# A change to a kernel

A Trainium2 kernel in raw Bass. Each change is traced through the code before it is run; then its result is given, and at the end why.

## The inputs

From the reference program:

~~~python
kernel_name = 'mk_conv_seq_d1_conv_nhwc128_r4_9134ee'
~~~

The reference program's inputs, by name, type and shape:

~~~text
x: float32 [8, 16, 128, 32]
L0_conv_g1: float32 [32]
L0_conv_b1: float32 [32]
L0_conv_qkv_w: float32 [32, 96]
L0_conv_qkv_b: float32 [96]
L0_conv_rpb: float32 [441, 4]
L0_conv_proj_w: float32 [32, 32]
L0_conv_proj_b: float32 [32]
L0_conv_g2: float32 [32]
L0_conv_b2: float32 [32]
L0_conv_fc1_w: float32 [32, 128]
L0_conv_fc1_b: float32 [128]
L0_conv_fc2_w: float32 [128, 32]
L0_conv_fc2_b: float32 [32]
~~~

## The kernel

This version passes the check below. Parts that the changes do not touch are left out, as marked.

~~~python
from contextlib import ExitStack
import concourse.bass as bass
from concourse import mybir
B, H, W, C = 8, 16, 128, 32
HEADS, HD = 4, 8
WH, WW, SHIFT = 4, 32, 2
TOK = WH * WW
GW = W // WW
NG = H // WH
WPI = GW * NG
F = 4 * C
IMG = WPI * C
SCALE = HD ** -0.5
EPS = 1e-5
SLOT_PARTS = ((0, 0, 0, 1, 2, 1), (2, 1, 0, 0, 0, 1))
HIGH, MID, LOW = 0, 1, 2
AUX = 6
NBUF = 3
ROW = GW * 2 * NG * TOK
PAIRS = B * WPI // 2
# ... lines 21 to 38 stand in the diff
        def sb(name, shape, dt=fp32):
            return ctx.enter_context(nc.sbuf_tensor(name, shape, dt))
        def sem(name):
            return ctx.enter_context(nc.semaphore(name))
        def two(name):
            return [sem(name + "0"), sem(name + "1")]
        X = sb("X", [128, B * IMG])
        par = sb("par", [128, NPCOL])
        def P(name):
            lo, hi = PCOL[name]
            return par[:, lo:hi]
# ... lines 50 to 56 left out
        wv = sb("wv_s", [128, 128])
        w1 = sb("w1_s", [128, F])
# ... lines 59 to 61 left out
        pb = sb("pb_full", [128, C])
# ... lines 63 to 79 left out
        yT = sb("yT", [128, 2, 512])
        yT2 = sb("yT2", [128, B, 512])
        va = sb("va", [128, 2, 16 + WPI * HEADS * 32])
# ... lines 83 to 89 stand in the diff
        m_tok = sb("m_tok", [128, 512])
        xT = sb("xT", [128, 512])
        res = sb("res", [128, 2, IMG])
        hT = [t[:, 2, :].bitcast(fp32) for t in (q_rows, k_rows)]
        def psum(name, cols):
            return ctx.enter_context(nc.psum_tensor(name, [128, cols], fp32))
# ... lines 96 to 102 stand in the diff
            return ps2 if j in (1, 3) else ps1
        def mlp_home(m, lo):
            return (pav, pch)[m % 2] if m < B - 1 else (Q1 if lo else Q0)
        d_x = [sem(f"d_x{b}") for b in range(B)]
        d_par, d_reli, d_relj = two("d_par"), sem("d_reli"), sem("d_relj")
        d_relraw, d_relscr = sem("d_relraw"), sem("d_relscr")
        d_aux = [sem(f"d_aux{i}") for i in range(NBUF)]
        d_scr = [sem("d_scr_hi"), sem("d_scr_mid"), sem("d_scr_lo")]
        d_first, d_aux_first = sem("d_first"), sem("d_aux_first")
        sel_zero, sel_ready, sel_done = sem("sel_zero"), sem("sel_ready"), sem("sel_done")
        q_first, k_first, k_last, lo_first = sem("q_first"), sem("k_first"), sem("k_last"), sem("lo_first")
        d_qk = [sem(f"d_qk{i}") for i in range(NBUF)]
        d_m = two("d_m")
        d_out = two("d_out")
        zero_q = [sem(f"zero_q{i}") for i in range(NBUF)]
        zero_k = [sem(f"zero_k{i}") for i in range(NBUF)]
        zero_ready, va_ready, half_ready = sem("zero_ready"), sem("va_ready"), sem("half_ready")
        w_ready, b_ps, b_ready, pb_ps, pb_ready = (sem("w_ready"), sem("b_ps"), sem("b_ready"), sem("pb_ps"),
                                                   sem("pb_ready"))
        ident_ready, reli_ready = sem("ident_ready"), sem("reli_ready")
        relj_hi, relj_rest, relj_mid, relj_low = sem("relj_hi"), sem("relj_rest"), sem("relj_mid"), sem("relj_low")
        sum_done, mean_done, xc_done, sq_done = two("sum_done"), two("mean_done"), two("xc_done"), two("sq_done")
        vsum_done, var_done, rstd_done, yn_done = two("vsum_done"), two("var_done"), two("rstd_done"), two("yn_done")
        yTp_done = two("yTp_done")
        yT_done, yT2_done, xpb_done, xmb_done = sem("yT_done"), sem("yT2_done"), sem("xpb_done"), sem("xmb_done")
        qk_done, hi_done, rest_done = sem("qk_done"), sem("hi_done"), sem("rest_done")
        mid_done, lo_done, vp_done, va_done = sem("mid_done"), sem("lo_done"), sem("vp_done"), sem("va_done")
        s1_done, max_done, mT_done = sem("s1_done"), sem("max_done"), sem("mT_done")
# ... lines 131 to 136 stand in the diff
        mtok_done, res_done, xT_done = sem("mtok_done"), sem("res_done"), sem("xT_done")
        rel_raw, rel_rest = prob[:, 2, 0:512], prob[:, 3, 0:512]
        block = ctx.enter_context(nc.Block())
        def after(eng, s, count):
            if count > 0:
                eng.wait_ge(s, count)
        def first_norm(n):
            return (1, 0) if n == 1 else (0, max(n - 1, 0))
        def second_norm(m):
            return 1, m + 1
        def img(b):
            return X[:, b * IMG:(b + 1) * IMG]
        def per_window(t):
            return t.rearrange("p (n c) -> p n c", c=C)
# ... lines 151 to 154 left out
        def gather_first(eng, part, qk):
            eng.wait_ge(d_scr[part], 16)
            eng.wait_ge((zero_q, zero_k)[qk][0], 1)
            for s in range(6):
                if SLOT_PARTS[qk][s] == part:
                    dst = (q_rows, k_rows)[qk][s:128:8, 0, :].rearrange("p (a n) -> p a n", n=512)
                    src = scratch[0, part].rearrange("u a k e n -> k e (u a) n")[qk]
                    eng.dma_start(dst[:, 4:8], src[:, 4:8]).then_inc(d_first, 16)
        def window_rows(P_, hh, wi):
            at = ((P_ % PPI // 2 * 2 + hh) * NG + 2 * (P_ % 2) + wi) * TOK
# ... lines 165 to 167 left out
        def gather(eng, n, part, qk):
            eng.wait_ge(d_scr[part], 16 * (n + 1))
            if n >= NBUF:
                eng.wait_ge(s2_done, PPI * (n - NBUF + 1))
            else:
                eng.wait_ge((zero_q, zero_k)[qk][n], 1)
            for s in range(6):
                if SLOT_PARTS[qk][s] == part:
                    dst = (q_rows, k_rows)[qk][s:128:8, n % NBUF, :].rearrange("p (a n) -> p a n", n=512)
                    src = scratch[n % 2, part].rearrange("u a k e n -> k e (u a) n")[qk]
                    eng.dma_start(dst, src).then_inc(d_qk[n % NBUF], 16)
# ... lines 179 to 185 left out
        def first_scores(p, place):
            if place == "end":
                return () if p in (5, 6) else range(p + LEAD + (p > 6), min(p + LEAD + 1 + (p > 6), PAIRS))
            return {(5, "scores"): (9,), (6, "bias"): (10,), (7, "values"): (11,)}.get((p, place), ())
        def first_maxima(p):
            return [j for place in ("values", "bias", "scores", "end") for j in first_scores(p, place)]
# ... lines 192 to 197 stand in the diff
            return p in (2, 4)
        @block.sync
        def _(sp):
            sp.dma_start(img(0), x[:, 0:IMG]).then_inc(d_x[0], 16)
            sp.dma_start(img(1), x[:, IMG:2 * IMG]).then_inc(d_x[1], 16)
            sp.dma_start(par[:, PSPLIT:], params[:, PSPLIT:]).then_inc(d_par[1], 16)
            sp.dma_start(prob[:, 2, 0:512], rel_j_in).then_inc(d_relraw, 16)
            sp.dma_start(img(2), x[:, 2 * IMG:3 * IMG]).then_inc(d_x[2], 16)
            sp.dma_start(prob[:, 0, 0:512], rel_i_in).then_inc(d_reli, 16)
            sp.dma_start(aux_first[:].bitcast(fp32),
                         aux_in.rearrange("k j n -> (k j) n")[:, 0:ROW // 4].rearrange("r (a n) -> a r n", n=256)) \
                .then_inc(d_aux_first, 16)
            def aux_rows(i):
                lo = 0 if i else ROW // 2
                sp.wait_ge(zero_q[i], 1)
                sp.dma_start(q_rows[AUX:128:8, i, lo:].bitcast(fp32), aux_in[0, :, lo // 2:]).then_inc(d_aux[i], 16)
                sp.wait_ge(zero_k[i], 1)
                sp.dma_start(k_rows[AUX:128:8, i, lo:].bitcast(fp32), aux_in[1, :, lo // 2:]).then_inc(d_aux[i], 16)
# ... lines 216 to 218 left out
            for part in range(3):
                sp.wait_ge((relj_hi, relj_mid, relj_low)[part], 1)
                sp.dma_start(rel_scratch[part].rearrange("j c n -> c j n"), rel_parts[:, part, :]).then_inc(d_relscr, 16)
            def scatter(n, part):
# ... lines 223 to 226 left out
                sp.wait_ge((hi_done, mid_done, lo_done)[part], low_parts(n, 1) if part == LOW else 2 * n + 2)
                sp.dma_start(scratch[n % 2, part].rearrange("u a k e n -> (a k e) u n"),
                             parts[:, n % 2, part, :, :]).then_inc(d_scr[part], 16)
            def clear_max(n):
                sp.wait_ge(s2_done, PPI * (n - NBUF + 1))
                dst = q_rows[AUX:128:32, n % NBUF, :].bitcast(fp32)
                sp.dma_start(dst, aux_in[0, 0:1, :].to_broadcast([4, ROW // 2])).then_inc(d_qk[n % NBUF], 16)
            def send_max(k):
                b, wx = k // GW, k % GW
# ... lines 236 to 241 stand in the diff
                             parts[:, 0, part, 1, :]).then_inc(d_scr[part], 16)
            scatter_first(HIGH)
            sp.wait_ge(d_relscr, 48)
            sp.dma_start(rel_j[0:96].rearrange("p c e h n -> p (c e h n)"),
                         rel_scratch.rearrange("a j c n -> (a j) (c n)")).then_inc(d_relj, 16)
# ... lines 247 to 252 left out
            for p in range(FIRST, PAIRS):
                b, s = p // PPI, p % PPI
# ... lines 255 to 261 left out
                if p == 0:
                    scatter(1, LOW)
                    gather(sp, 1, HIGH, 1)
# ... lines 265 to 270 stand in the diff
                    sp.dma_start(img(b + 4), x[:, (b + 4) * IMG:(b + 5) * IMG]).then_inc(d_x[b + 4], 16)
                if 2 <= n < B:
                    if s == 3:
# ... lines 274 to 298 left out
        def _(pool):
# ... lines 300 to 311 left out
            for qk in range(2):
                lo = PCOL["id3"][0] + 16 * qk
                for part in range(4):
                    at = [i for i in range(7) if (SLOT_PARTS[qk] + (3,))[i] == part]
# ... lines 316 to 319 left out
            def mean_of(t):
                i, seq = t
                pool.wait_ge(sum_done[i], seq + 1)
                after(pool, xc_done[i], seq)
                pool.tensor_scalar(mean[:, i, :], ssum[:, i, :], 1.0 / C, None, ALU.mult).then_inc(mean_done[i], 1)
            def variance_of(t):
                i, seq = t
                pool.wait_ge(vsum_done[i], seq + 1)
                after(pool, rstd_done[i], seq)
                pool.tensor_scalar(var[:, i, :], vsum[:, i, :], 1.0 / C, EPS, ALU.mult, ALU.add).then_inc(var_done[i], 1)
            def center(t, n):
                i, seq = t
                pool.wait_ge(mean_done[i], seq + 1)
                after(pool, yn_done[i], seq)
                pool.tensor_tensor(per_window(xc[:, i, :]), per_window(img(n)),
                                   mean[:, i, :].unsqueeze(2).to_broadcast([128, WPI, C]),
                                   ALU.subtract).then_inc(xc_done[i], 1)
            def power(t):
                i, seq = t
                pool.wait_ge(var_done[i], seq + 1)
                after(pool, yn_done[i], seq)
                pool.tensor_tensor(rstd[:, i, :], var[:, i, :], neghalf[:], ALU.pow).then_inc(rstd_done[i], 1)
            def scale(t):
                i, seq = t
                pool.wait_ge(rstd_done[i], seq + 1)
                pool.wait_ge(xc_done[i], seq + 1)
                if i == 1 and seq:
                    after(pool, yT2_done, seq - 1)
                else:
                    after(pool, yTp_done[i], seq)
                pool.tensor_tensor(per_window(yn[:, i, :]), per_window(xc[:, i, :]),
                                   rstd[:, i, :].unsqueeze(2).to_broadcast([128, WPI, C]),
                                   ALU.mult).then_inc(yn_done[i], 1)
# ... lines 353 to 358 left out
            def square(t):
                i, seq = t
                pool.wait_ge(xc_done[i], seq + 1)
                pool.wait_ge(vsum_done[i], seq)
                pool.tensor_tensor(sq[:, i, :], xc[:, i, :], xc[:, i, :], ALU.mult).then_inc(sq_done[i], 1)
# ... lines 364 to 367 left out
            def add_proj_bias(b):
                pool.wait_ge(pb_ready, 1)
                pool.wait_ge(xc_done[first_norm(b)[0]], first_norm(b)[1] + 1)
                pool.tensor_tensor(per_window(img(b)), per_window(img(b)),
                                   pb[:].unsqueeze(1).to_broadcast([128, WPI, C]), ALU.add).then_inc(xpb_done, 1)
            def add_mlp_bias(m):
                pool.wait_ge(xc_done[1], m + 2)
                pool.tensor_tensor(per_window(img(m)), per_window(img(m)),
                                   P("fc2b").unsqueeze(1).to_broadcast([128, WPI, C]), ALU.add).then_inc(xmb_done, 1)
            power(first_norm(0))
            power(first_norm(1))
            pool.wait_ge(yn_done[1], 1)
            center(first_norm(2), 2)
# ... lines 381 to 383 left out
            power(first_norm(2))
            scale(first_norm(2))
# ... lines 386 to 389 left out
            values_home(1)
            for p in range(0, PAIRS + 1):
                b, s = p // PPI, p % PPI
# ... lines 393 to 402 stand in the diff
                if s == 2 and n < B:
# ... lines 404 to 422 stand in the diff
            power(second_norm(B - 1))
            scale(second_norm(B - 1))
            add_mlp_bias(B - 1)
        @block.vector
        def _(dve):
            dve.memset(zero[:], 0.0).then_inc(zero_ready, 1)
            dve.memset(k_rows[:, 0, ROW // 2:].bitcast(fp32), 0.0).then_inc(zero_k[0], 1)
            def sums(t, n):
                i, seq = t
                after(dve, xc_done[i], seq)
                dve.tensor_reduce(ssum[:, i, :], per_window(img(n)), AX.X, ALU.add).then_inc(sum_done[i], 1)
            def means(t, n):
                i, seq = t
                sums(t, n)
                dve.wait_ge(sum_done[i], seq + 1)
                dve.tensor_scalar(mean[:, i, :], ssum[:, i, :], 1.0 / C, None, ALU.mult).then_inc(mean_done[i], 1)
            def square_sums(t):
                i, seq = t
                dve.wait_ge(sq_done[i], seq + 1)
                after(dve, rstd_done[i], seq)
                dve.tensor_reduce(vsum[:, i, :], per_window(sq[:, i, :]), AX.X, ALU.add).then_inc(vsum_done[i], 1)
            def variances(t):
# ... lines 445 to 447 left out
                dve.tensor_scalar(var[:, i, :], vsum[:, i, :], 1.0 / C, EPS, ALU.mult, ALU.add).then_inc(var_done[i], 1)
            def center(t, n):
                i, seq = t
                dve.wait_ge(mean_done[i], seq + 1)
                after(dve, yn_done[i], seq)
                dve.tensor_tensor(per_window(xc[:, i, :]), per_window(img(n)),
                                  mean[:, i, :].unsqueeze(2).to_broadcast([128, WPI, C]),
                                  ALU.subtract).then_inc(xc_done[i], 1)
            def scale(t):
                i, seq = t
                if i == 1 and seq:
                    after(dve, yT2_done, seq - 1)
                dve.wait_ge(rstd_done[i], seq + 1)
                dve.tensor_tensor(per_window(yn[:, i, :]), per_window(xc[:, i, :]),
                                  rstd[:, i, :].unsqueeze(2).to_broadcast([128, WPI, C]),
                                  ALU.mult).then_inc(yn_done[i], 1)
            def remainder(n, i, src):
# ... lines 465 to 470 left out
                dve.scalar_tensor_tensor(rest[:, u, :], src, qk_bias[:], parts[:, n % 2, HIGH, u, :],
                                         ALU.add, ALU.subtract).then_inc(rest_done, 1)
            def row_max(j):
                k = j // 2
                dve.wait_ge(s1_done, j + 1)
                if j % 2 == 0:
                    after(dve, mT_done, k - 1)
# ... lines 478 to 498 stand in the diff
                after(dve, res_done, m)
                dve.transpose(m_tok[:, lo:hi], mlp_home(m, lo)[:, lo:hi]).then_inc(mtok_done, 1)
            def add_residual(m, lo=0, hi=512):
                dve.wait_ge(mtok_done, m + 1 + lo // 256)
                dve.wait_ge(xmb_done, m + 1)
                after(dve, d_out[m % 2], 16 * (m // 2))
                dve.tensor_tensor(res[:, m % 2, lo:hi], m_tok[:, lo:hi], img(m)[:, lo:hi], ALU.add).then_inc(res_done, 1)
            def channels_second(m):
                i, seq = second_norm(m)
                dve.wait_ge(yn_done[i], seq + 1)
                dve.transpose(yT2[:, m, :], yn[:, i, :]).then_inc(yT2_done, 1)
            def square(t):
                i, seq = t
                dve.wait_ge(xc_done[i], seq + 1)
                after(dve, vsum_done[i], seq)
                dve.tensor_tensor(sq[:, i, :], xc[:, i, :], xc[:, i, :], ALU.mult).then_inc(sq_done[i], 1)
# ... lines 515 to 518 left out
            dve.tensor_tensor(wqk_c[:], P("wqk"), P("colscale"), ALU.mult).then_inc(w_ready, 1)
            dve.wait_ge(w_ready, 1)
            dve.tensor_scalar(wqk[:], wqk_c[:], P("g1"), None, ALU.mult).then_inc(w_ready, 1)
# ... lines 522 to 533 left out
            dve.tensor_copy(b1wide[:], P("b1").to_broadcast([128, 128])).then_inc(w_ready, 1)
            dve.tensor_scalar(wv[:], P("wv"), P("g1"), None, ALU.mult).then_inc(w_ready, 1)
            dve.tensor_scalar(w1[:], P("w1"), P("g2"), None, ALU.mult).then_inc(w_ready, 1)
# ... lines 537 to 545 left out
            dve.tensor_scalar(v_bias[:], Q0[:, 0:128], P("vb"), None, ALU.add).then_inc(b_ready, 1)
# ... lines 547 to 550 left out
            dve.tensor_tensor(f_bias[:], Q0[:, 128:129], P("fc1b"), ALU.add).then_inc(b_ready, 1)
            dve.wait_ge(pb_ps, 1)
            dve.tensor_tensor(pb[:], Q0[:, 256:256 + C], P("pb"), ALU.add).then_inc(pb_ready, 1)
# ... lines 554 to 556 left out
            dve.tensor_copy(k_rows[:, 0, 1024:1536], pch[:]).then_inc(k_first, 1)
# ... lines 558 to 560 left out
            row_max(2)
            row_max(3)
            remainder(1, 0, pav[:])
# ... lines 564 to 596 stand in the diff
                    row_max(j)
                if s == 4 and b == B - 1:
                    dve.wait_ge(x2_done, 2 * b)
                    means(second_norm(b - 1), b - 1)
                    center(second_norm(b - 1), b - 1)
                    square(second_norm(b - 1))
                    variances(second_norm(b - 1))
            add_attention(OCTETS - 2)
            channels_second(B - 2)
            copy_oT(OCTETS - 1)
            normalize(OCTETS - 1)
            copy_onT(OCTETS - 1)
            mlp_tokens(0)
            add_attention(OCTETS - 1)
            dve.wait_ge(x2_done, OCTETS)
# ... lines 612 to 631 left out
        def _(act):
            def square(t):
                i, seq = t
                act.wait_ge(xc_done[i], seq + 1)
                after(act, vsum_done[i], seq)
                act.activation(sq[:, i, :], xc[:, i, :], ACT.Square).then_inc(sq_done[i], 1)
            def copy_yT(n, src):
# ... lines 639 to 641 left out
                act.activation(yT[:, n % 2, :], src, ACT.Copy).then_inc(yT_done, 1)
# ... lines 643 to 647 left out
            def middle_part(n, i):
                act.wait_ge(rest_done, 2 * n + i + 1)
                after(act, d_scr[MID], 16 * (n - 1))
                act.activation(parts[:, n % 2, MID, slot(n, i), :], rest[:, slot(n, i), :], ACT.Copy).then_inc(mid_done, 1)
            def values(n):
# ... lines 653 to 655 left out
                src = pq[:].rearrange("p (u x) -> p u x", u=2)[:, :, 0:256].rearrange("p u (i c) -> p u i c", c=HD)
                act.activation(dst, src, ACT.Copy).then_inc(va_done, 1)
            def max_rows(k):
                act.wait_ge(mT_done, k + 1)
                after(act, d_m[k % 2], 16 * (k // 2))
                act.activation(m_rows[:, k % 2, :], Q1[0:32, 0:TOK], ACT.Copy).then_inc(mrow_done, 1)
# ... lines 662 to 670 left out
            act.dma_start(par[:, 0:PSPLIT], params[:, 0:PSPLIT]).then_inc(d_par[0], 16)
            act.wait_ge(zero_ready, 1)
            act.activation(k_rows[:, 1, :].bitcast(fp32), zero[:].to_broadcast([128, ROW // 2]),
                           ACT.Copy).then_inc(zero_k[1], 1)
            act.activation(q_rows[:, 1, :].bitcast(fp32), zero[:].to_broadcast([128, ROW // 2]),
                           ACT.Copy).then_inc(zero_q[1], 1)
            square(first_norm(0))
            act.wait_ge(d_par[0], 16)
            act.activation(ident_b[:], P("ident"), ACT.Copy).then_inc(ident_ready, 1)
            square(first_norm(1))
            act.wait_ge(d_par[1], 16)
            act.activation(id3_b[:], P("id3"), ACT.Copy).then_inc(ident_ready, 1)
            act.wait_ge(d_relraw, 16)
            act.activation(rel_parts[:, HIGH, :], rel_raw, ACT.Copy).then_inc(relj_hi, 1)
            copy_yT(0, Q0)
            act.wait_ge(relj_rest, 1)
            act.activation(rel_parts[:, MID, :], rel_rest, ACT.Copy).then_inc(relj_mid, 1)
            act.wait_ge(d_reli, 16)
            act.activation(rel_i[:].rearrange("p e h n -> p (e h n)"), prob[:, 0, 0:512],
                           ACT.Copy).then_inc(reli_ready, 1)
# ... lines 691 to 697 left out
            act.activation(q_rows[:, 0, 0:1024], ps1[:], ACT.Copy).then_inc(q_first, 1)
            act.wait_ge(sel_done, 2)
            act.activation(k_rows[:, 0, 1536:2048], pav[:], ACT.Copy).then_inc(k_last, 1)
            act.activation(q_rows[:, 0, 1024:2048], pq[:], ACT.Copy).then_inc(q_first, 1)
            square(first_norm(2))
            gather_first(act, MID, 0)
            gather_first(act, MID, 1)
            for p in range(FIRST, PAIRS):
                b, s = p // PPI, p % PPI
                n = b + 2
                if p >= 0 and n < B:
                    if s == 0:
                        copy_yT(n, Q1 if b else Q0)
                    if s == 1:
# ... lines 712 to 721 stand in the diff
                        act.wait_ge(va_ready, 4)
                    values(b + 1)
# ... lines 724 to 737 stand in the diff
                    middle_part(n, s // 2)
                if p == -1:
                    act.wait_ge(va_ready, 2)
                    values(0)
                    high_part(1, 0, pav[:])
                    high_part(1, 1, pch[:])
                    middle_part(1, 0)
# ... lines 745 to 752 stand in the diff
                    gelu(m, 1)
            act.wait_ge(fc1_done, 2 * B)
            for lo in (0, 256):
                dst = hT[(B - 1) % 2][:, 1024:2048].rearrange("p (w n) -> p w n", n=512)[:, :, lo:lo + 256]
                src = FC1[(2 * B - 1) % 3][:].rearrange("p (w n) -> p w n", n=512)[:, :, lo:lo + 256]
                act.activation(dst, src, ACT.Gelu, bias=f_bias[:]).then_inc(gelu_done, 1)
        @block.tensor
        def _(pe):
            def transpose_first(n, dst):
                i, seq = first_norm(n)
                pe.wait_ge(yn_done[i], seq + 1)
                for g in range(NG):
                    mm = pe.transpose(dst[:, 128 * g:128 * (g + 1)], yn[:, i, 128 * g:128 * (g + 1)], P("ident"))
# ... lines 766 to 779 stand in the diff
                        at = 128 * g + 64 * c
                        for u in range(2):
                            rows = slice(64 * u, 64 * (u + 1))
                            mm = pe.matmul((Q1, Q0)[u][64 * c:64 * (c + 1), 64 * g:64 * (g + 1)],
                                           yT[rows, n % 2, at:at + 64], wv[rows, rows], start=True, stop=True)
                mm.then_inc(vp_done, 1)
            def transpose_max(k):
                pe.wait_ge(mmid_done, k + 1)
                if k:
                    pe.wait_ge(mrow_done, k)
                    pe.wait_ge(va_done, min((2 * k + 1) // PPI + 1, B))
# ... lines 791 to 812 left out
            def scores_s1(j):
# ... lines 814 to 824 left out
                for hh in range(2):
                    for wi in range(2):
                        rows = window_rows(j, hh, wi)
                        at = 256 * hh + 128 * wi
                        for c in range(2):
                            half = slice(rows.start + 64 * c, rows.start + 64 * (c + 1))
                            for e in range(2):
                                mm = pe.matmul(home[64 * c:64 * (c + 1), 512 * e + at:512 * e + at + TOK],
# ... lines 833 to 835 left out
                mm.then_inc(s1_done, 1)
# ... lines 837 to 847 left out
            def scores_s2(j):
# ... lines 849 to 851 left out
                for hh in range(2):
                    for wi in range(2):
                        rows = window_rows(j, hh, wi)
                        at = 256 * hh + 128 * wi
                        for c in range(2):
                            half = slice(rows.start + 64 * c, rows.start + 64 * (c + 1))
                            for e in range(2):
                                mm = pe.matmul(ps2[64 * c:64 * (c + 1), 512 * e + at:512 * e + at + TOK],
# ... lines 860 to 863 left out
            def weighted_values(j):
# ... lines 865 to 872 left out
                for wi in range(2):
                    g, wx = 2 * (j % 2) + wi, j % PPI // 2
                    for h in range(HEADS):
                        at = 16 * (1 - wi) + (((wx // 2 * NG + g) * 2 + wx % 2) * HEADS + h) * 32
                        src = (h % 2) * 512 + (h // 2) * 256 + wi * 128
                        mm = pe.matmul(pav[32 * h:32 * (h + 1), 128 * (j % 4):128 * (j % 4 + 1)],
# ... lines 879 to 881 left out
            def fc1(m):
# ... lines 883 to 892 left out
                for wx in range(GW):
                    bank = FC1[(2 * m + wx // 2) % 3][:, 512 * (wx % 2):512 * (wx % 2 + 1)]
                    mm = pe.matmul(bank, w1[32 * wx:32 * (wx + 1), :], yT2[32 * wx:32 * (wx + 1), m, :], start=True,
# ... lines 896 to 898 left out
            def fc2_last():
# ... lines 900 to 902 left out
                for half in range(2):
                    lo, hi = 256 * half, 256 * (half + 1)
                    pe.wait_ge(gelu_done, 2 * B + half)
                    for wx in range(GW):
                        mm = pe.matmul(mlp_home(B - 1, lo)[32 * wx:32 * (wx + 1), lo:hi], P("w2"),
                                       hT[(B - 1) % 2][:, 512 * wx + lo:512 * wx + hi], start=False, stop=True)
                    mm.then_inc(fc2_done, 1)
            def fc2(m):
                pe.wait_ge(gelu_done, 2 * m + (2 if m < B - 1 else 0))
                if m == 0:
                    pe.wait_ge(oT_done, OCTETS)
                elif m == 1:
                    pe.wait_ge(x2_done, OCTETS)
# ... lines 916 to 920 left out
                for lo, hi in parts_of:
                    for wx in range(GW):
                        mm = pe.matmul(mlp_home(m, lo)[32 * wx:32 * (wx + 1), lo:hi], P("w2"),
                                       hT[m % 2][:, 512 * wx + lo:512 * wx + hi], start=True, stop=True)
                    mm.then_inc(fc2_done, 1)
            pe.wait_ge(w_ready, 1)
            mm = pe.matmul(ps1[:, 0:1], wqk_c[0:64, :], P("b1")[0:64, :], start=True, stop=True)
            mm.then_inc(b_ps, 1)
# ... lines 929 to 931 left out
            def select_rows(blocks, homes, spare=0):
                for part in (3, HIGH, MID, LOW):
# ... lines 934 to 936 left out
                    if part < 3:
                        pe.wait_ge((hi_done, mid_done, lo_first)[part], 1)
                    for qk in range(2):
                        for i, a in enumerate(blocks):
                            rows = slice(32 * a, 32 * a + 32)
                            src = aux_first[rows, :] if part == 3 else parts[rows, 0, part, 0, :]
                            mm = pe.matmul(homes[qk][i], sel[rows, qk, part, :], src, start=part == 3, stop=part == LOW)
                mm.then_inc(sel_done, 1)
# ... lines 945 to 952 left out
            pe.matmul(Q0[:, 0:128], P("wv"), b1wide[:], start=True, stop=True)
            pe.matmul(Q0[:, 128:129], P("w1")[0:32, :], P("b2")[0:32, :], start=True, stop=True).then_inc(b_ps, 1)
# ... lines 955 to 959 left out
            pe.matmul(Q0[:, 256:256 + C], v_bias[:], P("wpb"), start=True, stop=True).then_inc(pb_ps, 1)
# ... lines 961 to 965 left out
            select_rows((2, 3), ((Q1, Q0), (pch[:], pav[:])))
            pe.wait_ge(reli_ready, 1)
# ... lines 968 to 1002 stand in the diff
                n = b + 2
                def first_ahead(place):
# ... lines 1005 to 1013 stand in the diff
                        pe.wait_ge(va_done, n - 1)
                        pe.wait_ge(mrow_done, p // 2 + 1)
                        transpose_first(n, Q1)
# ... lines 1017 to 1023 stand in the diff
                        pe.wait_ge(rest_done, 2 * n + 2)
                    project_v(b + 1)
                if p > 6 and p % 2 == 0 and (p + 2) // 2 < GROUPS and not rows_behind_bias(p):
# ... lines 1027 to 1031 left out
                if p == -3:
                    pe.wait_ge(q_first, 2)
                    keep_busy(3, Q0[:, 0:128])
                if p == -1:
                    project_v(0)
                if 0 <= p - AV_LAG < PAIRS:
# ... lines 1038 to 1081 left out
def _pack(p):
# ... lines 1083 to 1087 left out
    def part(name):
        lo, hi = PCOL[name]
        return a[:, lo:hi]
# ... lines 1091 to 1093 left out
    scale = np.tile(np.repeat([SCALE, 1.0], 16), 4).astype(np.float32)
    put("qks", scale[:, None])
    put("colscale", scale[None, :])
    put("vb", np.tile(p["qkv_b"][2 * C:], GW)[:, None])
# ... lines 1098 to 1100 left out
    put("w1", np.tile(p["fc1_w"], (GW, 1)))
    put("w2", p["fc2_w"])
    put("id3", np.tile(np.eye(32, dtype=np.float32), (4, 1)))
    wqk, wv, wp, qkb = part("wqk"), part("wv"), part("wp"), part("qkb")
    part("wpb")[0:C] = p["proj_w"]
    for hh in range(2):
        heads = [2 * hh + e for e in range(2)]
        for qk in range(2):
            cols = np.concatenate([C * qk + HD * h + np.arange(HD) for h in heads])
            for wx in range(GW):
                at = 64 * (wx % 2) + 32 * hh + 16 * qk
                wqk[C * wx:C * (wx + 1), at:at + 16] = p["qkv_w"][:, cols]
                qkb[at:at + 16, 0] = p["qkv_b"][cols]
    for wx in range(GW):
        wv[C * wx:C * (wx + 1), C * wx:C * (wx + 1)] = p["qkv_w"][:, 2 * C:]
    for gp in range(2):
        for h in range(HEADS):
# ... lines 1118 to 1123 stand in the diff
    t = rpb.T.reshape(2, 2, 2 * WH - 1, 2 * WW - 1)
    y, xx = np.divmod(np.arange(TOK), WW)
    dy, dx = y[:, None] - y[None, :] + WH - 1, xx[:, None] - xx[None, :] + WW - 1
# ... lines 1127 to 1130 left out
def _aux():
    import numpy as np
    y, xx = np.divmod(np.arange(TOK), WW)
    below, right = y >= WH - SHIFT, xx >= WW - SHIFT
    q = np.zeros((16, GW, 2, NG, TOK), np.float32)
    k = np.zeros((16, GW, 2, NG, TOK), np.float32)
# ... lines 1137 to 1148 left out
    return np.ascontiguousarray(packed.astype(np.uint32)).view(np.float32)
def kernel(**inputs):
# ... lines 1151 to 1155 left out
    arrays = {"x_tok": _to_tokens(p["x"]), "params": _pack(p), "bias_i": rel_i, "bias_j": rel_j, "aux_rows": _aux()}
    nc = bacc.Bacc("TRN2", target_bir_lowering=False, num_devices=1)
    ins = [nc.dram_tensor(k, v.shape, mybir.dt.float32, kind="ExternalInput").ap() for k, v in arrays.items()]
# ... lines 1159 to 1164 stand in the diff
~~~

## The check

Each version is built for the chip and then run in the instruction-level simulator with its race detector on. The run must end, and the outputs must be finite and agree with the reference within bounds. A version can fail by a data race, a semaphore race, a deadlock, NaN or inf, wrong values, a read of memory that it has not written, or a refusal by the build. The simulator fills memory that was never written with NaN and refuses most reads of bytes that still belong to an earlier tile.

## Change 1, to the kernel above

~~~diff
--- before.py
+++ after.py
@@ -21,18 +21,19 @@
 PPI = WPI // 2
 GROUPS = PAIRS // 2
 OCTETS = PAIRS // 4
+BY_ROWS = 11
 LEAD = 4
 AV_LAG = 2
 NPROB = 4
 _WIDTHS = dict(g1=1, b1=1, qkb=1, qks=1, colscale=128, wqk=128, ident=128, id3=32,
-               g2=1, b2=1, fc1b=1, fc2b=C, vb=1, wv=128, wp=128, wpb=C, pb=C, w1=F, w2=C)
+               g2=1, b2=1, fc1b=1, fc2b=C, vb=1, wv=128, wp=128, wpr=64, wpb=C, pb=C, w1=F, w2=C)
 PCOL, _at = {}, 0
 for _n, _w in _WIDTHS.items():
     PCOL[_n] = (_at, _at + _w)
     _at += _w
 NPCOL = _at
 PSPLIT = PCOL["g2"][0]
-def swin_kernel(nc, x, params, rel_i_in, rel_j_in, aux_in, scratch, rel_scratch, out):
+def swin_kernel(nc, x, params, rel_i_in, rel_j_in, aux_in, scratch, rel_scratch, sum_scratch, out):
     fp32, bf16 = mybir.dt.float32, mybir.dt.bfloat16
     ALU, ACT, AX = mybir.AluOpType, mybir.ActivationFunctionType, mybir.AxisListType
     with ExitStack() as ctx:
@@ -83,7 +84,11 @@
         m_parts = sb("m_parts", [128, 2, 32])
         m_rows = sb("m_rows", [32, 2, TOK], bf16)
         prob = sb("prob", [128, NPROB, 1024])
-        oT = sb("oT", [128, 512])
+        oT = sb("oT", [128, 2, 512])
+        sums_col = sb("sums_col", [128, 2, 32])
+        rec_col = sb("rec_col", [128, 2, 32])
+        rec_wide = sb("rec_wide", [128, 2, 512])
+        scaled = sb("scaled", [128, 512])
         rec = sb("rec", [128, 32])
         onorm = sb("onorm", [128, 256])
         onT = sb("onT", [128, 256])
@@ -96,7 +101,6 @@
         ps1, ps2, pqc = psum("ps1", 1024), psum("ps2", 1024), psum("pq", 1536)
         pav = psum("pav", 512)
         pq, pch = pqc[:, 0:1024], pqc[:, 1024:1536]
-        po = pqc[:, 512:1536].rearrange("p (g x) -> p g x", g=NG)[:, :, 0:2 * C]
         Q1, Q0 = pq[:, 0:512], pq[:, 512:1024]
         FC1 = (ps1, pq, ps2)
         def first_home(j):
@@ -131,6 +135,8 @@
         mmid_done, mrow_done = sem("mmid_done"), sem("mrow_done")
         s2_done, exp_done, av_done = sem("s2_done"), sem("exp_done"), sem("av_done")
         oT_done, otok_done, rec_done, on_done = sem("oT_done"), sem("otok_done"), sem("rec_done"), sem("on_done")
+        d_sums, d_recs, d_wide = two("d_sums"), two("d_recs"), two("d_wide")
+        rcol_done, scaled_done = sem("rcol_done"), sem("scaled_done")
         onTp_done, onT_done, proj_done, x2_done = (sem("onTp_done"), sem("onT_done"), sem("proj_done"),
                                                    sem("x2_done"))
         fc1_done, gelu_done, fc2_done = sem("fc1_done"), sem("gelu_done"), sem("fc2_done")
@@ -192,6 +198,13 @@
         def middles(p):
             odd = [j for j in first_maxima(p - 1) if j % 2 == 1] if p - 1 >= 0 else []
             return [j // 2 for j in odd]
+        def second_begin(m):
+            return PPI * (m + 2) if 2 * m + 1 < BY_ROWS else PPI * (m + 1) + 4
+        def second_due(p, steps):
+            return [m for m in range(B - 2) if p - second_begin(m) == steps]
+        def octet_at(p, steps, rows):
+            q, r = divmod(p - steps, 4)
+            return r == 0 and (0 <= q < BY_ROWS if rows else BY_ROWS <= q < OCTETS)
         def rows_behind_bias(p):
             return p in (-2, 0, 6) or p > 0 and p % PPI == 0 and p // PPI + 2 < B
         def late_rows(p):
@@ -236,6 +249,15 @@
                 sp.wait_ge(mrow_done, k + 1)
                 sp.dma_start(q_rows[AUX:128:32, b % NBUF, wx * 1024:(wx + 1) * 1024],
                              m_rows[:, k % 2, :]).then_inc(d_m[k % 2], 16)
+            def write_recs(q):
+                sp.wait_ge(rcol_done, q + 1)
+                after(sp, d_wide[q % 2], 16 * (q // 2))
+                sp.dma_start(sum_scratch[q % 2], rec_col[:, q % 2, :]).then_inc(d_recs[q % 2], 16)
+            def spread_recs(q):
+                sp.wait_ge(d_recs[q % 2], 16 * (q // 2 + 1))
+                after(sp, scaled_done, q - 1)
+                sp.dma_start(rec_wide[:, q % 2, :],
+                             sum_scratch[q % 2].unsqueeze(1).to_broadcast([8, 16, 512])).then_inc(d_wide[q % 2], 16)
             def scatter_first(part):
                 sp.wait_ge((hi_done, mid_done, lo_done)[part], low_parts(0, 1) if part == LOW else 2)
                 sp.dma_start(scratch[0, part, 1].rearrange("a k e n -> (a k e) n"),
@@ -265,6 +287,10 @@
                     gather(sp, 1, MID, 0)
                     gather(sp, 1, LOW, 0)
                     gather(sp, 1, LOW, 1)
+                if octet_at(p, 7, True):
+                    write_recs((p - 7) // 4)
+                if octet_at(p, 8, True):
+                    spread_recs((p - 8) // 4)
                 if p == 3:
                     aux_rows(2)
                 if s == (1 if b else 3) and b + 4 < B:
@@ -393,10 +419,9 @@
                 n = b + 2
                 for k in middles(p):
                     middle_max(k)
-                if s == 0 and 0 <= b - 2 < B - 2:
-                    scale(second_norm(b - 2))
-                if s == 1 and 0 <= b - 2 < B - 2:
-                    add_mlp_bias(b - 2)
+                for m in second_due(p, 0):
+                    mean_of(second_norm(m))
+                    center(second_norm(m), m)
                 if s == 1 and b + 3 < B:
                     mean_of(first_norm(b + 3))
                     center(first_norm(b + 3), b + 3)
@@ -404,19 +429,21 @@
                     low_part(n, 0)
                 if s == 2 and b < B:
                     add_proj_bias(b)
-                if s == 4 and 0 <= b - 1 < B - 2:
-                    mean_of(second_norm(b - 1))
-                    center(second_norm(b - 1), b - 1)
+                for m in second_due(p, 3):
+                    variance_of(second_norm(m))
+                    power(second_norm(m))
                 if s == 4 and n < B:
                     low_part(n, 1)
+                for m in second_due(p, 4):
+                    scale(second_norm(m))
                 if s == 5 and b + 3 < B:
                     variance_of(first_norm(b + 3))
                     power(first_norm(b + 3))
                     scale(first_norm(b + 3))
-                if s == 7 and 0 <= b - 1 < B:
-                    if b - 1 < B - 2:
-                        variance_of(second_norm(b - 1))
-                    power(second_norm(b - 1))
+                for m in second_due(p, 7 if p < PAIRS - PPI else 5):
+                    add_mlp_bias(m)
+                if p == PAIRS - 1:
+                    power(second_norm(B - 2))
                 if p == PAIRS:
                     add_mlp_bias(B - 2)
             square(second_norm(B - 1))
@@ -478,21 +505,28 @@
                 dst = full_max(k).rearrange("p e (a g) -> p e a g", g=NG)[:, :, :, 2 * (j % 2):2 * (j % 2) + 2]
                 dve.tensor_reduce(dst, first_home(j)[:].rearrange("p (a u n) -> p a u n", u=2, n=TOK), AX.X, ALU.max,
                                   negate=True).then_inc(max_done, 1)
+            def invert_sums(q):
+                dve.wait_ge(d_sums[q % 2], 16 * (q // 2 + 1))
+                after(dve, d_recs[q % 2], 16 * (q // 2))
+                dve.reciprocal(rec_col[:, q % 2, :], sums_col[:, q % 2, :]).then_inc(rcol_done, 1)
+            def scale_values(q):
+                dve.wait_ge(d_wide[q % 2], 16 * (q // 2 + 1))
+                after(dve, proj_done, q)
+                dve.tensor_tensor(scaled[:], oT[:, q % 2, :], rec_wide[:, q % 2, :], ALU.mult).then_inc(scaled_done, 1)
             def normalize(q):
-                dve.wait_ge(otok_done, q + 1)
+                r = q - BY_ROWS
+                dve.wait_ge(otok_done, r + 1)
                 o = pch[:].rearrange("p (n c) -> p n c", c=16)
-                after(dve, on_done, q)
+                after(dve, on_done, r)
                 dve.reciprocal(rec[:].unsqueeze(2), o[:, :, HD:HD + 1]).then_inc(rec_done, 1)
-                dve.wait_ge(rec_done, q + 1)
+                dve.wait_ge(rec_done, r + 1)
                 dve.tensor_tensor(onorm[:].rearrange("p (n d) -> p n d", d=HD), o[:, :, 0:HD],
                                   rec[:].unsqueeze(2).to_broadcast([128, 32, HD]), ALU.mult).then_inc(on_done, 1)
             def add_attention(q):
                 dve.wait_ge(proj_done, q + 1)
                 dve.wait_ge(xpb_done, q // 2 + 1)
                 xs = img(q // 2).rearrange("p (g t c) -> p t g c", g=NG, t=GW)[:, 2 * (q % 2):2 * (q % 2) + 2]
-                src = po.rearrange("p g (t c) -> p t g c", c=C)
-                if q >= OCTETS - 2:
-                    src = pch[:, 0:256].rearrange("p (t g c) -> p t g c", t=2, g=NG)
+                src = (Q0 if q < BY_ROWS else pch)[:, 0:256].rearrange("p (t g c) -> p t g c", t=2, g=NG)
                 dve.tensor_tensor(xs, xs, src, ALU.add).then_inc(x2_done, 1)
             def mlp_tokens(m, lo=0, hi=512):
                 dve.wait_ge(fc2_done, m + 1 + lo // 256)
@@ -564,33 +598,39 @@
             remainder(1, 1, pch[:])
             def copy_oT(q):
                 dve.wait_ge(av_done, 4 * q + 4)
-                dve.wait_ge(otok_done, q)
-                dve.tensor_copy(oT[:], pav[:]).then_inc(oT_done, 1)
+                dve.wait_ge(otok_done, q - 1 - BY_ROWS)
+                dve.tensor_copy(oT[:, q % 2, :], pav[:]).then_inc(oT_done, 1)
             def copy_onT(q):
-                dve.wait_ge(onTp_done, q + 1)
+                dve.wait_ge(onTp_done, q - BY_ROWS + 1)
                 dve.wait_ge(proj_done, q)
                 dve.tensor_copy(onT[:], pch[:, 0:256]).then_inc(onT_done, 1)
             for p in range(PAIRS):
                 b, s = p // PPI, p % PPI
                 n = b + 2
-                if p % 4 == 0 and 0 <= (p - 8) // 4 < OCTETS:
+                if octet_at(p, 12, True):
+                    add_attention((p - 12) // 4)
+                if octet_at(p, 8, False):
                     add_attention((p - 8) // 4)
+                if octet_at(p, 7, True):
+                    invert_sums((p - 7) // 4)
+                if octet_at(p, 11, True):
+                    scale_values((p - 11) // 4)
                 if s == 0 and 3 <= b + 3 < B:
                     dve.wait_ge(d_x[b + 3], 16)
                     sums(first_norm(b + 3), b + 3)
-                if p % 4 == 2 and 0 <= (p - 6) // 4 < OCTETS:
+                if octet_at(p, 6, False):
                     normalize((p - 6) // 4)
                 if p >= 0 and n < B and s in (1, 3):
                     remainder(n, s // 2, (Q1, Q0)[s // 2])
-                if s == 6 and 0 <= b - 2 < B - 2:
-                    channels_second(b - 2)
-                if s == 4 and 0 <= b - 1 < B - 2:
-                    dve.wait_ge(x2_done, 2 * b)
-                    sums(second_norm(b - 1), b - 1)
+                for m in second_due(p, 7):
+                    channels_second(m)
+                for m in second_due(p, 0):
+                    dve.wait_ge(x2_done, 2 * m + 2)
+                    sums(second_norm(m), m)
                 if s == 5 and 3 <= b + 3 < B:
                     square_sums(first_norm(b + 3))
-                if s == 7 and 0 <= b - 1 < B - 2:
-                    square_sums(second_norm(b - 1))
+                for m in second_due(p, 3):
+                    square_sums(second_norm(m))
                 if s == 7 and b == B - 1:
                     scale(second_norm(b - 1))
                 for j in first_maxima(p):
@@ -712,10 +752,10 @@
                         high_part(n, 0, Q1)
                     if s == 2:
                         high_part(n, 1, Q0)
-                if p % 4 == 3 and 0 <= (p - 7) // 4 < OCTETS:
+                if octet_at(p, 7, False):
                     q = (p - 7) // 4
-                    act.wait_ge(onTp_done, q + 1)
-                    after(act, proj_done, q)
+                    act.wait_ge(onTp_done, q - BY_ROWS + 1)
+                    act.wait_ge(proj_done, q)
                     act.activation(onT[:], pch[:, 0:256], ACT.Copy).then_inc(onT_done, 1)
                 if s == 5 and 1 <= b + 1 < B:
                     if b == 0:
@@ -724,14 +764,22 @@
                 if p % 4 == 1 and 0 <= (p - 5) // 4 < OCTETS:
                     q = (p - 5) // 4
                     act.wait_ge(av_done, 4 * q + 4)
-                    after(act, otok_done, q)
-                    act.activation(oT[:], pav[:], ACT.Copy).then_inc(oT_done, 1)
+                    if q - 2 < BY_ROWS:
+                        after(act, scaled_done, q - 1)
+                    else:
+                        act.wait_ge(otok_done, q - 1 - BY_ROWS)
+                    act.activation(oT[:, q % 2, :], pav[:], ACT.Copy).then_inc(oT_done, 1)
                 if p % 2 == 0 and 0 <= (p + 2) // 2 < GROUPS and not late_rows(p):
                     max_rows((p + 2) // 2)
                 if 0 <= p < PAIRS:
                     exponential(p)
                 if late_rows(p):
                     max_rows((p + 2) // 2)
+                if octet_at(p, 5, True):
+                    q = (p - 5) // 4
+                    act.wait_ge(oT_done, q + 1)
+                    after(act, rcol_done, q - 1)
+                    act.dma_start(sums_col[:, q % 2, :], oT[HD:128:16, q % 2, :]).then_inc(d_sums[q % 2], 16)
                 if p == 0:
                     gather(act, 1, MID, 1)
                 if p >= 0 and n < B and s in (1, 3):
@@ -745,8 +793,8 @@
                     middle_part(1, 1)
                 if s == 3 and 3 <= b + 3 < B:
                     square(first_norm(b + 3))
-                if s == 5 and 0 <= b - 1 < B - 2:
-                    square(second_norm(b - 1))
+                for m in second_due(p, 1):
+                    square(second_norm(m))
             for m in range(B):
                 gelu(m, 0)
                 if m < B - 1:
@@ -766,14 +814,14 @@
                 mm.then_inc(yTp_done[i], 1)
             def project_qk(n, banks):
                 pe.wait_ge(yT_done, n + 1)
-                after(pe, x2_done, 2 * n - 5)
+                after(pe, x2_done, min(2 * n - 6, BY_ROWS))
                 for c in range(2):
                     for u in range(2):
                         rows, cols = slice(64 * u, 64 * (u + 1)), slice(64 * c, 64 * (c + 1))
                         mm = pe.matmul(banks[u][cols, :], wqk[rows, cols], yT[rows, n % 2, :], start=True, stop=True)
                 mm.then_inc(qk_done, 1)
             def project_v(n):
-                after(pe, x2_done, 2 * n - 2)
+                after(pe, x2_done, min(2 * n - 3, BY_ROWS))
                 pe.wait_ge(mrow_done, max(PPI * n // 2, 1))
                 for g in range(NG):
                     for c in range(2):
@@ -968,35 +1016,34 @@
             pe.wait_ge(ident_ready, 1)
             def tokens_first(q):
                 pe.wait_ge(oT_done, q + 1)
-                after(pe, x2_done, q)
+                if q > BY_ROWS:
+                    pe.wait_ge(x2_done, q)
                 for u in range(4):
-                    mm = pe.transpose(pch[:, 128 * u:128 * (u + 1)], oT[:, 128 * u:128 * (u + 1)], P("ident"))
+                    mm = pe.transpose(pch[:, 128 * u:128 * (u + 1)], oT[:, q % 2, 128 * u:128 * (u + 1)], P("ident"))
                 mm.then_inc(otok_done, 1)
             def channels_first(q):
-                pe.wait_ge(on_done, q + 1)
+                pe.wait_ge(on_done, q - BY_ROWS + 1)
                 for t in range(2):
                     mm = pe.transpose(pch[:, 128 * t:128 * (t + 1)], onorm[:, 128 * t:128 * (t + 1)], P("ident"))
                 mm.then_inc(onTp_done, 1)
-            def project_out(q):
-                pe.wait_ge(onT_done, q + 1)
-                if q >= OCTETS - 2:
-                    for t in range(2):
-                        mm = pe.matmul(pch[:, 128 * t:128 * (t + 1)], onT[:, 128 * t:128 * (t + 1)], P("wp"),
-                                       start=True, stop=True)
-                    mm.then_inc(proj_done, 1)
-                    return
-                b = q // 2 + 1
-                if q % 2 == 0:
+            def project_rows(q):
+                pe.wait_ge(scaled_done, q + 1)
+                b = (4 * q + 12) // PPI
+                if q % 2 == 1:
                     pe.wait_ge(va_done, min(b + 1, B))
                 elif b + 2 < B:
                     pe.wait_ge(rest_done, 2 * (b + 2) + 2)
+                for j in range(4):
+                    for c in range(4):
+                        at = 128 * j + 32 * c
+                        mm = pe.matmul(Q0[32 * c:32 * (c + 1), 64 * j:64 * (j + 1)], scaled[:, at:at + 32], P("wpr"),
+                                       start=True, stop=True)
+                mm.then_inc(proj_done, 1)
+            def project_out(q):
+                pe.wait_ge(onT_done, q - BY_ROWS + 1)
                 for t in range(2):
-                    for c in range(2):
-                        at = 128 * t + 64 * c
-                        for gp in range(2):
-                            rows = slice(64 * gp, 64 * (gp + 1))
-                            mm = pe.matmul(po[64 * c:64 * (c + 1), 2 * gp:2 * gp + 2, C * t:C * (t + 1)],
-                                           onT[rows, at:at + 64], P("wp")[rows, rows], start=True, stop=True)
+                    mm = pe.matmul(pch[:, 128 * t:128 * (t + 1)], onT[:, 128 * t:128 * (t + 1)], P("wp"),
+                                   start=True, stop=True)
                 mm.then_inc(proj_done, 1)
             for p in range(FIRST, PAIRS):
                 b, s = p // PPI, p % PPI
@@ -1005,9 +1052,11 @@
                     for j in first_scores(p, place) if p >= 0 else ():
                         bias_s1(j)
                         scores_s1(j)
-                if p % 4 == 3 and 0 <= (p - 7) // 4 < OCTETS:
+                if octet_at(p, 7, False):
                     channels_first((p - 7) // 4)
-                if p % 4 == 0 and 0 <= (p - 8) // 4 < OCTETS:
+                if octet_at(p, 12, True):
+                    project_rows((p - 12) // 4)
+                if octet_at(p, 8, False):
                     project_out((p - 8) // 4)
                 if p >= 0 and n < B:
                     if s == 0 and b:
@@ -1017,7 +1066,7 @@
                     if s == 1:
                         pe.wait_ge(mrow_done, (p - 1 + 2) // 2 + 1)
                         project_qk(n, (Q0, Q1))
-                if p % 4 == 2 and 0 <= (p - 6) // 4 < OCTETS:
+                if octet_at(p, 6, False):
                     tokens_first((p - 6) // 4)
                 if s == 5 and 1 <= b + 1 < B:
                     if n < B:
@@ -1118,6 +1167,11 @@
             for wi in range(2):
                 at, g = 64 * gp + 16 * h + 8 * wi, 2 * gp + wi
                 wp[at:at + HD, C * g:C * (g + 1)] = p["proj_w"][HD * h:HD * (h + 1)]
+    wpr = part("wpr")
+    for h in range(HEADS):
+        for wi in range(2):
+            at = 32 * h + 16 * wi
+            wpr[at:at + HD, C * wi:C * (wi + 1)] = p["proj_w"][HD * h:HD * (h + 1)]
     return a
 def _rel(rpb):
     import numpy as np
@@ -1159,6 +1213,7 @@
     scratch = nc.dram_tensor("slots", (2, 3, 2, 4, 2, 16, 512), mybir.dt.bfloat16, kind="Internal").ap()
     out = nc.dram_tensor("y_tok", (TOK, B * IMG), mybir.dt.float32, kind="ExternalOutput").ap()
     rel_scratch = nc.dram_tensor("bias_parts", (3, 32, GW, 512), mybir.dt.bfloat16, kind="Internal").ap()
-    swin_kernel(nc, *ins, scratch, rel_scratch, out)
+    sum_scratch = nc.dram_tensor("value_sums", (2, 8, 512), mybir.dt.float32, kind="Internal").ap()
+    swin_kernel(nc, *ins, scratch, rel_scratch, sum_scratch, out)
     r = run_bass_kernel_spmd(nc, [arrays], core_ids=[0])
     return _from_tokens(r.results[0]["y_tok"])
~~~

### Trace

1. Hunks in order.
- Constants: BY_ROWS=11; `wpr` (64 columns) joins `par`. SBUF: `oT` becomes two slots; `sums_col`, `rec_col`, `rec_wide`, `scaled` are new; `po` goes.
- Semaphores: `d_sums`, `d_recs`, `d_wide` (pairs), `rcol_done`, `scaled_done`. Helpers: `second_begin`, `second_due`, `octet_at`.
- SP: `write_recs`, `spread_recs`. Pool: second norm retimed.
- DVE: `invert_sums`, `scale_values`; `normalize`, `copy_oT`, `copy_onT` recounted, `add_attention` with a new source; loop retimed.
- ACT: onT and oT copies, new sums DMA, square retimed.
- PE: waits of `project_qk` and `project_v`, `tokens_first`, `channels_first`, new `project_rows`, `project_out` only on pch.
- Host: `wpr` values, DRAM `value_sums`.

2. Sizes: PPI=8, PAIRS=64, OCTETS=16. SBUF growth per partition is 2048+256+256+4096+2048+256 = 8960 bytes. The total cannot be formed, as lines are left out. The large printed buffers (X 16 KiB, yT2 16 KiB, prob 16 KiB, va about 16 KiB) show no squeeze.

3. Is the layout of the row path right? The old `normalize` viewed 16-column groups with the sum at HD, so oT rows are 32h+16wi+d and the sum is at 32h+16wi+8. `oT[HD:128:16]` gives 8 rows, 8..120. `sums_col` has 128x32 = 4096 = 8x512 elements; `rec_col` written to `sum_scratch` (8,512) restores that flat order. The spread repeats row i on partitions 16i..16i+15, so each value row meets its own reciprocal. `wpr` sits at 32h+16wi with columns C*wi. This agrees.

4. Are unequal DMA shapes legal? The loaded `aux_first` already pairs a 128-row SBUF side with a [4,32,256] source. Each SBUF side here steps partitions only in dim 0 ([8,512], [128,32], [128,512]), which is what the Trainium skill's "DMA: Bandwidth & Descriptors" asks. The repeated source dimension is a broadcast, and a source may repeat.

5. `project_rows`: lhsT is scaled[:, 128j+32c : +32], K=128, M=32; output is Q0[32c:32c+32, 64j:64j+64], start partition a multiple of 32, 256 columns in one bank. Column 64j+32wi equals t*128+g*32 with t=j//2, g=2(j%2)+wi, the order read by `"p (t g c) -> p t g c"`. Each matmul is complete (start, stop), so a cleared bit loses nothing. Rows 9..15 of oT meet zero weights; the passing version already copied them from pav with the rest of oT. The weight fill relies on an initially zero array, on an unprinted line, as `wp` does.

6. Slots of the reciprocal chain. ACT DMA(q) at p=4q+5 waits `oT_done` q+1 and `rcol_done` q-1, so the reader q-2 of `sums_col` is finished. `invert_sums(q)` at 4q+7 waits 16*(q//2+1) and `d_recs` 16*(q//2), which is the write-out of q-2. `write_recs` waits `rcol_done` q+1 and `d_wide` 16*(q//2), so the scratch slot was read. `spread_recs` at 4q+8 waits `d_recs` and `scaled_done` q-1, so `rec_wide` was read by q-2. First trips 0 and 1 have zero counts; q=10 wants 96, 80, 96, matching six even octets. Can two DMAs fill one semaphore? On each parity the next DMA is issued only after a chain that waited for the full previous count. That holds for all three pairs.

7. oT slots: octet q overwrites q-2. For q<=12 the wait is `scaled_done` q-1; q=12 asks 11, the final value, reached at DVE p=51, before ACT p=53. q=13 asks `otok_done` 1 (octet 11), q=14 asks 2, q=15 asks 3. The sums DMA of q-2 is behind scaled(q-2). `scaled` itself: `after(dve, proj_done, q)` covers the read by q-1.

8. Q0 against its other users. Odd q=2b-3 at p=8b: wait va_done>=b+1, so values(b) has left Q0. Even q at 8b+4: wait rest_done 2(b+2)+2, the remainder from Q0 at s=3. Going the other way, `project_qk` at 8b+1 wants x2>=2n-6=2b-2, which includes octet 2b-3. `project_v(b+1)` at s=5 wants 2(b+1)-3=2b-1, which includes octet 2b-2. n=7 in `project_v` asks 11, octet 10.

9. q=10 at p=52 has b=6, b+2=B, so neither branch waits. Could it overwrite Q0 while add_attention(9) reads? It waits `scaled_done` 11. DVE at p=48 runs add_attention(9), then `dve.wait_ge(x2_done, 2 * m + 2)` with m=4, that is 10, and only later scale_values(10) at p=51. The read is finished by an explicit wait. Closed.

10. The switch to pch: tokens_first(11) at p=50 has no x2 wait, but no row octet uses pch, and its last setup readers belong to image 1. Counts of `otok_done`, `on_done`, `onTp_done` start at r=0. The pch view and full `wp` match the form of the old last two octets.

11. Deadlock at the switch? ACT p=51 copies onT(11) after proj_done>=11, given by project_rows(10) at PE p=52. exponential(51) stands behind it on ACT. PE in p=51 needs weighted_values(49) and scores_s2(51), which depend on exponentials up to 50. At p=52 project_rows(10) is coded before project_out(11), and needs only scaled(10), DVE p=51. Next DVE p=52 adds 10 (Q0), then 11 (pch). No cycle in printed lines; the waits inside `scores_s2` and `weighted_values` are left out.

12. Deadlock early: PE p=12 needs rest_done 8 (DVE p=11) and scaled 1 (DVE p=11), which needs the spread at SP p=8, the write at p=7, invert at DVE p=7, the DMA at ACT p=5. All go backward in p. SP's `write_recs` at p=7 waits for DVE's p=7.

13. Second norm: begins are 16,24,32,40,48 and 52. Sums wait x2_done 2m+2; m=0 needs octet 1, added at DVE p=16 earlier in that iteration; m=5 needs 12, given at 52. scale(5) on Pool at p=56 wants yT2_done 5, from channels_second(4) at p=55. DVE's scale for m=6 at p=63 wants 6, from p=59. The p=60 wait for 14 is met by add_attention(13) just before. MLP bias: m=4 at 55, m=5 at 57 (steps 5), m=6 at p=64, each once and in order; each waits for its own centering.

14. Tails: DVE adds octet 14 after the loop; the onT copy for 14 is at p=63; octet 15 stays in the tail. PE's tail is left out, but the helper names keep their meaning. `octet_at` with negative p gives negative q, hence false.

15. Weighing: nothing found fails. The riskiest access is project_rows(10) into Q0 without its own wait, closed by `dve.wait_ge(x2_done, 2 * m + 2)` at p=48. Remaining risk lies in omitted lines and unequal shapes in the SBUF to SBUF copy. The forecast is a pass.

Verdict before the run: it passes the check (chance of passing: 84 in 100).

### Result

The version deadlocked.

~~~text
DeadlockException: Deadlock detected!
simulate(): machine quiescent with 8 timeline(s) still parked — deadlock:
  Core 0: PL waits for DVE, DVE waits for PE, PE waits for PL.
  Core 0: PL is stuck at I-838 (TensorTensor, kernel.py:360): yn_done1 (Sem171) is 5 and must be >= 6. DVE I-1378 (TensorTensor, kernel.py:488) would add 1, but comes 32 instructions after I-1326, where DVE is stuck; 3 more instructions would add to it.
  Core 0: DVE is stuck at I-1326 (TensorReduce, kernel.py:506): s1_done (Sem185) is 59 and must be >= 60. PE I-5950 (Matmult, kernel.py:880) would add 1, but comes 55 instructions after I-5891, where PE is stuck; 4 more instructions would add to it.
  Core 0: PE is stuck at I-5891 (EventSemaphore, just before kernel.py:845): mmid_done (Sem188) is 28 and must be >= 29. PL I-845 (TensorTensor, kernel.py:393) would add 1, but comes 4 instructions after I-838, where PL is stuck; 3 more instructions would add to it.
  Core 0: SP is stuck at I-459 (DMACopy, kernel.py:250): mrow_done (Sem189) is 28 and must be >= 29. ACT I-1987 (Activation, kernel.py:701) would add 1, but comes 3 instructions after I-1983, where ACT is stuck; 3 more instructions would add to it.
  Core 0: ACT is stuck at I-1983 (EventSemaphore, just before kernel.py:677): xc_done1 (Sem161) is 6 and must be >= 7. PL I-838 (TensorTensor, kernel.py:360) would add 1, but PL is stuck at it; 2 more instructions would add to it.
~~~

## Trying a fix

Pool is stuck at I-838, `center(second_norm(5), 5)`: with seq 6 it needs `yn_done1` 6 and finds 5. Increment 6 belongs to `scale(second_norm(4))`. The new `second_begin` gives 48 for m=4 and 52 for m=5, so `second_due(52, 4)` and `second_due(52, 0)` both fire. Pool's loop codes the centering first, so Pool waits for its own later instruction. The named DVE scale, I-1378, is only a later increment. `middle_max(28)` at p=53 stays behind, hence PE's `mmid_done` 28 of 29 and DVE's `s1_done`; ACT's `xc_done1` 6 of 7 is its square of m=5. The repair must issue scale m=4 before center m=5, keeping the `xc` slot guarded. Reordering the two loops does so; all other begins lie 8 apart, and no other printed pair collides.

~~~diff
--- before.py
+++ after.py
@@ -420,4 +420,6 @@
                 for k in middles(p):
                     middle_max(k)
+                for m in second_due(p, 4):
+                    scale(second_norm(m))
                 for m in second_due(p, 0):
                     mean_of(second_norm(m))
@@ -435,6 +437,4 @@
                 if s == 4 and n < B:
                     low_part(n, 1)
-                for m in second_due(p, 4):
-                    scale(second_norm(m))
                 if s == 5 and b + 3 < B:
                     variance_of(first_norm(b + 3))
~~~

At p=52 scale m=4 needs only the power from p=51 and `yT2_done` 4, given by `channels_second(3)` at DVE p=47, so `yn_done1` reaches 6 before the centering. For the other images scale merely moves ahead of `low_part(n, 1)`. Counts and space stay as they were. The later scale in this loop, m=5 at p=56, waits on earlier steps. The remaining risk is a race or wrong value that the deadlock hid, above all in the sums DMA, the row projection or the tail. Chance of passing: 85 in 100.

The patched version passed the check.

The run confirms that issuing `scale(second_norm(4))` before the centering of m=5 ends the deadlock, and that no race or wrong value was behind it; no chip ran it. Every wait stays, so this cures. It gives up the earlier place of `low_part(n, 1)`, now behind `scale` for m=0 to 3. "needs only" is false: `scale` also waits for `xc_done[1]` 6. "no other printed pair collides" is too wide if it means sharing a step: `channels_second(4)` and `square_sums(5)` share DVE's p=55, and `power(second_norm(5))` and `add_mlp_bias(4)` share Pool's p=55, each pair in a harmless order.

## Why change 1 failed

An engine's queue is in order, so a wait that can be met only by an increment later in the same queue, or by one that depends on it, never ends; the code and the message decide this. Before the change distance protected the lines: `center` for image m ran at 8(m+1)+4 and its `scale` at 8(m+2), four steps before the next `center`. A chip would hang too (not run): the Trainium skill's "Debugging Trainium Hangs" lists unsatisfiable waits as a cause.

The trace in hindsight. Step 13 went wrong. It wrote "begins are 16,24,32,40,48 and 52" and checked `x2_done`, `yT2_done` and the bias order, but never `yn_done`, the wait inside `center`. With a gap of 4 between the last two begins and `scale` due after 4 steps, the order of the two Pool loops had to be read as well; the patched version changes that order.

Steps 11 and 12 sought cycles only at the pch switch and early on. The "No cycle in printed lines" of step 11 was too wide, and step 15's "nothing found fails" inherited the gap. The recounted numbers of steps 6 and 8, the reciprocal chain and the Q0 waits, hold.

To carry over. When a change makes the spacing between pipelined items uneven, find the loop trips where two items' stages fall together or change places and check, on each in-order queue, that the stage that increments is issued before the next item's stage that waits for it.
